# A change to a kernel

A Trainium2 kernel in Tile. Each change is traced through the code before it is run; then its result is given, and at the end why.

## The inputs

From the reference program:

~~~python
kernel_name = 'mk_conv_attn_hybrid_d2_conv_nchw128_c3f0bf'
~~~

The reference program's inputs, by name, type and shape:

~~~text
x: float32 [4, 128, 64, 64]
L0_conv_Wq: float32 [2, 4, 32, 128]
L0_conv_Wk: float32 [2, 4, 32, 128]
L0_conv_Wv: float32 [2, 4, 32, 128]
L0_conv_Wo: float32 [2, 4, 128, 32]
L0_conv_cpe_w: float32 [128, 1, 3, 3]
L0_conv_cpe_b: float32 [128]
L0_conv_ln_g: float32 [1, 128, 1, 1]
L0_conv_ln_b: float32 [1, 128, 1, 1]
L1_attn_W: float32 [384, 128]
L1_attn_b: float32 [384]
L1_ffn_W: float32 [128, 128]
L1_ffn_V: float32 [128, 128]
L1_ffn_gamma: float32 [128]
L1_ffn_beta: float32 [128]
~~~

## The kernel

This version passes the check below. Parts that the changes do not touch are left out, as marked.

~~~python
import math
from contextlib import ExitStack
import concourse.bass as bass
import concourse.tile as tile
from concourse import mybir
from concourse.masks import make_identity
from concourse._compat import with_exitstack
F32 = mybir.dt.float32
BF16 = mybir.dt.bfloat16
AF = mybir.ActivationFunctionType
ALU = mybir.AluOpType
AX = mybir.AxisListType
PSUM = bass.MemoryType.PSUM
P = 128
B, H, W = 4, 64, 64
T = H * W
WS = 16
NB = H // WS
WT = WS * WS
BR, HEADS, HD = 2, 4, 32
KR = 2
BLOCKS = ((0, 6, 0), (6, 10, 4), (10, 16, 8))
BAND = WS * W
NCH = BAND // P
BIG = 1.0e30
LAM = 0.5
SEGS = 128
SEG = T // SEGS
NH = 2 * NB
HSEGS = SEGS // NH
WARM = 11
TOL = 5e-7
TINY, HUGE = 1e-30, 1e30
QROWS = 4
NQT = WS // QROWS
QT = QROWS * WS
QKEY0 = (0, 2, 6, 8)
@with_exitstack
def conv_attn_hybrid(ctx: ExitStack, tc: tile.TileContext, ins: dict, out: bass.AP):
    nc = tc.nc
    fast = ExitStack()
    const = fast.enter_context(tc.tile_pool(name="const", bufs=1))
    dram = fast.enter_context(tc.tile_pool(name="dram", bufs=1, space=bass.MemoryType.DRAM))
    dram4 = fast.enter_context(tc.tile_pool(name="dram4", bufs=4, space=bass.MemoryType.DRAM))
    resd = [dram.tile([P, 2 * NB, BAND // 2], F32, name=f"resd{b}") for b in range(B)]
    def loaded(name, shape, dt=F32, src=None, eng=None):
        t = const.tile(shape, dt, name=name)
        (eng or nc.sync).dma_start(t, ins[name] if src is None else src)
        return t
    ident = const.tile([P, P], F32, name="ident")
    make_identity(nc, ident)
    ones = const.tile([P, P], F32, name="ones")
    nc.vector.memset(ones, 1.0)
    zeros = const.tile([P, P], BF16, name="zeros")
    nc.vector.memset(zeros, 0.0)
    causal = const.tile([P, P], F32, name="causal")
# ... lines 57 to 66 left out
    mhalf = const.tile([P, NCH], F32, name="mhalf")
    nc.vector.memset(mhalf, -0.5)
    ln_g = loaded("ln_g", [P, 1], eng=nc.scalar)
    ln_b = loaded("ln_b", [P, 1], eng=nc.scalar)
    cpe_w = loaded("cpe_w", [P, 9], eng=nc.scalar)
    cpe_b = loaded("cpe_b", [P, 1], eng=nc.scalar)
    wqT = loaded("wqT", [P, BR * P], eng=nc.scalar)
    wkT = loaded("wkT", [P, BR * P], eng=nc.scalar)
    wvT = loaded("wvT", [P, BR * P], eng=nc.scalar)
    mask_k = loaded("mask_k", [P, P], BF16, eng=nc.scalar)
    mask_q = loaded("mask_q", [P, BR * WT], BF16, eng=nc.scalar)
    pad_c = loaded("pad_c", [P, 16], eng=nc.scalar)
    woT = loaded("woT", [P, BR, P], eng=nc.scalar)
    awT = loaded("awT", [P, 3 * P], eng=nc.scalar)
    ab = loaded("ab", [P, 3], eng=nc.scalar)
    abv = loaded("abv", [P, P], src=ins["abv"].partition_broadcast(P), eng=nc.scalar)
    fwT = loaded("fwT", [P, P], eng=nc.scalar)
    fvT = loaded("fvT", [P, P], eng=nc.scalar)
    gamma = loaded("gamma", [P, 1], eng=nc.scalar)
    beta = loaded("beta", [P, 1], eng=nc.scalar)
    nc.vector.tensor_scalar(cpe_w[:, 4:5], cpe_w[:, 4:5], 1.0, None, ALU.add)
    rect = math.sqrt(1.0 + LAM * LAM * (BR - 1))
    nc.vector.tensor_scalar(woT[:, 0], woT[:, 0], 1.0 / rect, None, ALU.mult)
    nc.vector.tensor_scalar(woT[:, 1], woT[:, 1], LAM / rect, None, ALU.mult)
    ab1 = const.tile([P, 2], F32, name="ab1")
    nc.vector.tensor_scalar(ab1, ab[:, :2], 1.0, None, ALU.add)
    dmax = const.tile([P, 16], F32, name="dmax")
    nc.vector.memset(dmax, 1.0)
    dmin = const.tile([P, 16], F32, name="dmin")
    nc.vector.memset(dmin, 1.0)
    v1s = []
    for i in range(2):
        t = const.tile([P, 4, P + 1], F32, name=f"v1_{i}")
        nc.vector.memset(t, 1.0)
        v1s.append(t)
    stats = const.tile([P, B * T // 512, 6], F32, name="stats")
    wx = const.tile([P, B, NH, SEG, HSEGS], F32, name="wx")
    main = ExitStack()
    p1 = main.enter_context(tc.tile_pool(name="p1", bufs=1))
    p2 = main.enter_context(tc.tile_pool(name="p2", bufs=2))
    p3 = main.enter_context(tc.tile_pool(name="p3", bufs=3))
    px = main.enter_context(tc.tile_pool(name="px", bufs=3))
    p6 = main.enter_context(tc.tile_pool(name="p6", bufs=6))
    ps = main.enter_context(tc.tile_pool(name="ps", bufs=8, space=PSUM))
    class InOrder:
        def __init__(self, engine):
            self.engine = engine
        def __getattr__(self, name):
            op = getattr(self.engine, name)
            return lambda *a, **k: tc.keep_in_program_order(op(*a, **k))
    pe, dve, act, pool = map(InOrder, (nc.tensor, nc.vector, nc.scalar, nc.gpsimd))
    def bank():
        return ps.tile([P, 512], F32, tag="bank", name="bank")
    def run(g):
        for _ in g:
            pass
    bands = [(b, wi) for b in range(B) for wi in range(NB)]
    scale = HD ** -0.5
    def measured(pieces, eps):
        n = len(pieces)
        st = p3.tile([P, 4, 6], F32, tag="st", name="st")
        mv = p3.tile([P, 4, 2], F32, tag="mv", name="mv")
        for j, piece in enumerate(pieces):
            dve.bn_stats(st[:, j, :], piece)
        for j in range(n):
            dve.bn_aggr(mv[:, j, :], st[:, j, :])
        rs = p3.tile([P, 4], F32, tag="rs", name="rs")
        pool.tensor_scalar(rs[:, :n], mv[:, :n, 1], eps, 1.0, ALU.add, ALU.mult)
        pool.tensor_tensor(rs[:, :n], rs[:, :n], mhalf[:, :n], ALU.pow)
        return pieces, mv, rs
    def normed(found, tiles, tag):
        pieces, mv, rs = found
        xn = tiles.tile([P, 4, P], F32, tag=tag, name=tag)
        for j, piece in enumerate(pieces):
            dve.tensor_scalar(
                xn[:, j, :], piece, mv[:, j, 0:1], rs[:, j : j + 1], ALU.subtract, ALU.mult
            )
        return xn
    def turned(xn, j0, n):
        tps = bank()
        for j in range(n):
            pe.transpose(tps[:, j * P : (j + 1) * P], xn[:, j0 + j, :], ident)
        return tps
    xin = {}
    ypads = {}
    y2s = {}
    heads = {}
    def load_head(n):
        b, wi = bands[n]
        heads[n] = p1.tile([P, P], F32, tag="head", name="head")
        nc.sync.dma_start(heads[n], ins["xt"][b, wi, :, 0, :])
    def load(n):
        b, wi = bands[n]
        xin[n] = p3.tile([P, NCH, P], F32, tag="xin", name="xin")
        nc.sync.dma_start(xin[n], ins["xt"][b, wi])
    def padded(n):
        if n not in ypads:
            ypads[n] = p2.tile([P, WS + 2, W + 2], F32, tag="ypad", name="ypad")
        return ypads[n]
    def norm_rows(n):
        b, wi = bands[n]
        y = padded(n)
        below = wi < NB - 1
        first, end = (0 if wi == 0 else 1), NCH + below
        def evict(dst, src):
            act.activation(dst, src, AF.Identity, bias=ln_b, scale=ln_g)
        groups = [(0, 4), (4, 8), (8, 9)] if wi == 0 else [(1, 5), (5, end)]
        found = None
        for g in range(len(groups) + 1):
            if g:
                j0, j1 = groups[g - 1]
                xn = normed(found, p2, "xf")
            if g < len(groups):
                found = measured(
                    [xin[n][:, j, :] if j < NCH else heads.pop(n + 1) for j in range(*groups[g])],
                    1e-6,
                )
            if g:
                rows = turned(xn, 0, j1 - j0)[:, : (j1 - j0) * P]
                rows = rows.rearrange("p (r w) -> p r w", w=W)
                k1 = min(2 * j1 + 1, WS + 2)
                evict(y[:, 2 * j0 + 1 : k1, 1 : W + 1], rows[:, : k1 - 2 * j0 - 1, :])
                if j1 > NCH:
                    evict(padded(n + 1)[:, 1:3, 1 : W + 1], rows[:, 2 * (NCH - j0) :, :])
            yield
        ks = slice(1, WS + 1 + below)
        pool.tensor_copy(y[:, ks, 0:1], y[:, ks, 1:2])
        pool.tensor_copy(y[:, ks, W + 1 :], y[:, ks, W : W + 1])
        if wi == 0:
            pool.tensor_copy(y[:, 0, :], y[:, 1, :])
        if below:
            pool.tensor_copy(padded(n + 1)[:, 0, :], y[:, WS, :])
        else:
            pool.tensor_copy(y[:, WS + 1, :], y[:, WS, :])
    def taps(y2, y, c0, width):
        for tap in range(9):
            dy, dx = divmod(tap, 3)
            src = y[:, dy : dy + WS, c0 + dx : c0 + dx + width]
            if tap == 0:
                act.activation(y2, src, AF.Identity, bias=cpe_b, scale=cpe_w[:, 0:1])
            else:
                dve.scalar_tensor_tensor(
                    y2, src, cpe_w[:, tap : tap + 1], y2, ALU.mult, ALU.add
                )
            if tap % 8:
                yield
    def convolve_first():
        y = ypads.pop(0)
        for half in range(2):
            y2w = p2.tile([P, 2, WT], F32, tag="y2w", name="y2w")
            for k in range(2):
                y2 = y2w[:, k, :].rearrange("p (r c) -> p r c", c=WS)
                run(taps(y2, y, (2 * half + k) * WS, WS))
            y2s[0, half] = y2w
    def convolve(n, half):
        y = ypads[n] if half == 0 else ypads.pop(n)
        y2 = p2.tile([P, WS, 2 * WS], F32, tag="y2", name="y2")
        yield from taps(y2, y, half * 2 * WS, 2 * WS)
        y2w = p2.tile([P, 2, WT], F32, tag="y2w", name="y2w")
        act.copy(
            y2w.rearrange("p n (r c) -> p n r c", c=WS),
            y2.rearrange("p r (n c) -> p n r c", c=WS),
        )
        y2s[n, half] = y2w
    def window_inputs(w, n, wj):
        y2 = y2s[n, wj // 2][:, wj % 2, :]
        for name, wT in (("q", wqT), ("k", wkT)):
            pps = bank()
            for br in range(BR):
                pe.matmul(
                    pps[:, br * WT : (br + 1) * WT],
                    wT[:, br * P : (br + 1) * P],
                    y2,
                    start=True,
                    stop=True,
                )
            w[name] = p2.tile([P, BR * WT], F32, tag=name, name=name)
            act.copy(w[name], pps)
            yield
        vps = bank()
        v_sb = p2.tile([P, 3, BR * P], F32, tag="v_sb", name="v_sb")
        for e in range(2):
            pe.matmul(
                vps[:, e * 256 : (e + 1) * 256],
                y2[:, e * P : (e + 1) * P],
                wvT,
                start=True,
                stop=True,
            )
        act.copy(v_sb[:, 0::2, :], vps.rearrange("p (e t) -> p e t", e=2))
        nc.sync.dma_start(v_sb[:64, 1, :], v_sb[64:, 0, :])
        nc.sync.dma_start(v_sb[64:, 1, :], v_sb[:64, 2, :])
        w["v"] = v_sb
        yield
    pieces = [(br, n) for br in range(BR) for n in range(len(BLOCKS))]
    def spans(br, n):
        r0, r1, key0 = BLOCKS[n]
        return slice(br * WT + r0 * WS, br * WT + r1 * WS), br * WT + key0 * WS
    def logits(w):
        sps = [bank() for _ in range(HEADS)]
        for h in range(HEADS):
            rows = slice(h * HD, (h + 1) * HD)
            pe.matmul(sps[h], mask_k[rows], mask_q[rows], start=True, stop=False)
        for br, n in pieces:
            cols, k0 = spans(br, n)
            for h in range(HEADS):
                rows = slice(h * HD, (h + 1) * HD)
                pe.matmul(
                    sps[h][:, cols],
                    w["k"][rows, k0 : k0 + P],
                    w["q"][rows, cols],
                    start=False,
                    stop=(br, n) == pieces[-1],
                )
        for h in range(HEADS):
            es = p2.tile([P, BR * WT], F32, tag=f"es{h}", name=f"es{h}")
            act.activation(es, sps[h], AF.Exp, scale=scale)
            w["es", h] = es
    def weighted(w):
        ops, dps = bank(), bank()
        for h in range(HEADS):
            rows = slice(h * HD, (h + 1) * HD)
            pe.matmul(dps[rows], ones[:, :HD], w["es", h], start=True, stop=True)
        den = p1.tile([P, BR * WT], F32, tag="den", name="den")
        act.copy(den, dps)
        dc = p2.tile([P, 16], F32, tag="dc", name="dc")
        nc.sync.dma_start(dc, den[::HD, :])
        yield
        for br, n in pieces:
            cols, _ = spans(br, n)
            for h in range(HEADS):
                rows = slice(h * HD, (h + 1) * HD)
                c0 = br * P + h * HD
                pe.matmul(
                    ops[rows, cols],
                    w["v"][:, n, c0 : c0 + HD],
                    w["es", h][:, cols],
                    start=(br, n) == pieces[0],
                    stop=(br, n) == pieces[-1],
                )
        o_sb = p1.tile([P, BR * WT], F32, tag="o_sb", name="o_sb")
        act.copy(o_sb, ops)
        dve.tensor_tensor(dc, dc, pad_c, ALU.add)
        rc = p2.tile([P, 16], F32, tag="rc", name="rc")
        dve.reciprocal(rc, dc)
        dve.tensor_tensor(dmax, dmax, dc, ALU.max)
        dve.tensor_tensor(dmin, dmin, dc, ALU.min)
        rd = dram4.tile([HEADS, BR * WT], F32, tag="rd", name="rd")
        nc.sync.dma_start(rd.rearrange("h (a e) -> (h a) e", e=16), rc)
        rden = p1.tile([P, BR * WT], F32, tag="rden", name="rden")
        nc.sync.dma_start(rden, rd.unsqueeze(1).to_broadcast([HEADS, HD, BR * WT]))
        w["o"], w["rden"] = o_sb, rden
        yield
    oTs = {}
    def scaled(n, wj, w):
        if wj == 0:
            oTs[n] = p1.tile([P, BR, WS, W], F32, tag="oT", name="oT")
        pool.tensor_tensor(
            oTs[n][:, :, :, wj * WS : (wj + 1) * WS],
            w["o"].rearrange("p (a r c) -> p a r c", a=BR, c=WS),
            w["rden"].rearrange("p (a r c) -> p a r c", a=BR, c=WS),
            ALU.mult,
        )
    states = {}
    class Half:
        def __init__(self, n, s):
            self.n, self.s = n, s
            self.b, self.hb = bands[n][0], 2 * bands[n][1] + s
    def output0(h):
        oT = oTs[h.n].rearrange("p a r c -> p a (r c)")
        h.x = px.tile([P, 4, P], F32, tag="x1", name="x1")
        yps = bank()
        for j in range(4):
            t = slice((4 * h.s + j) * P, (4 * h.s + j + 1) * P)
            for br in range(BR):
# ... lines 342 to 347 left out
                )
        dve.tensor_tensor(
            h.x,
            yps.rearrange("p (j c) -> p j c", c=P),
# ... lines 352 to 354 left out
        if h.s == 1:
            del oTs[h.n], xin[h.n]
    def measure(h):
        h.found = measured([h.x[:, j, :] for j in range(4)], 1e-5)
    def norm(h):
        h.xn = normed(h.found, p3, "xn")
    def turn(h):
        h.xl = p2.tile([P, 512], F32, tag="xl", name="xl")
        act.copy(h.xl, turned(h.xn, 0, 4))
    def feature(h, m):
        zps = bank()
        pe.matmul(zps, awT[:, m * P : (m + 1) * P], h.xl, start=True, stop=True)
        low = p2.tile([P, 512], F32, tag="low", name="low")
        act.activation(low, zps, AF.Exp, bias=ab[:, m : m + 1])
        f = p2.tile([P, 512], F32, tag=f"f{m}", name=f"f{m}")
        dve.tensor_scalar(low, low, 1.0, None, ALU.min)
        dve.scalar_tensor_tensor(f, zps, ab1[:, m : m + 1], low, ALU.add, ALU.max)
        return f
    def queries(h):
        h.qT = feature(h, 0)
    def keys(h):
        h.kT = feature(h, 1)
    def values(h):
# ... lines 378 to 386 left out
        h.v1 = v1s[h.s]
        dve.tensor_tensor(
            h.v1[:, :, :P],
            vvps.rearrange("p (j d) -> p j d", d=P),
# ... lines 391 to 393 left out
    def turn_keys(h):
        tps = bank()
        for j in range(4):
            pe.transpose(tps[:, j * P : (j + 1) * P], h.kT[:, j * P : (j + 1) * P], ident)
        h.k1 = p2.tile([P, 512], F32, tag="k1", name="k1")
        act.copy(h.k1, tps)
    def scores(h):
        aps = bank()
        for j in range(4):
            c = slice(j * P, (j + 1) * P)
            pe.matmul(aps[:, c], h.kT[:, c], h.qT[:, c], start=True, stop=True)
        h.aT = p2.tile([P, 4, P], F32, tag="aT", name="aT")
        dve.tensor_tensor(
            h.aT,
            aps.rearrange("p (j d) -> p j d", d=P),
            causal.unsqueeze(1).to_broadcast([P, 4, P]),
            ALU.mult,
        )
    def accumulate(h):
        h.states = [states.get(h.b)]
        for e in range(2):
# ... lines 415 to 421 left out
            for d in ds:
                new = p6.tile([P, P + 1], F32, tag="state", name="state")
                if h.states[-1] is None:
                    dve.tensor_copy(new, d)
                else:
                    dve.tensor_tensor(new, h.states[-1], d, ALU.add)
                h.states.append(new)
        states[h.b] = h.states.pop()
    def attend(h, e):
        nps = bank()
# ... lines 432 to 444 left out
        rd = p3.tile([P, 2, 1], F32, tag="rd", name="rd")
        dve.tensor_scalar(rd, nv[:, :, P:], 1e-6, None, ALU.add)
        dve.reciprocal(rd, rd)
        for i in range(2):
            x = h.x[:, 2 * e + i, :]
            dve.scalar_tensor_tensor(x, nv[:, i, :P], rd[:, i, :], x, ALU.mult, ALU.add)
    def keep(h):
        rs = p1.tile([P, SEG, HSEGS], F32, tag="rs_o", name="rs_o")
        act.copy(rs, turned(h.x, 0, 4).rearrange("p (k s) -> p s k", s=SEG))
        nc.sync.dma_start(resd[h.b][:, h.hb], rs.rearrange("p s k -> p (s k)"))
    def turn_last(h):
        h.xl = p2.tile([P, 512], F32, tag="xl2", name="xl2")
        act.copy(h.xl, turned(h.xn, 0, 4))
    def product(h):
        wps = bank()
        pe.matmul(wps, fwT, h.xl, start=True, stop=True)
        act.copy(wx[:, h.b, h.hb], wps.rearrange("p (k s) -> p s k", s=SEG))
        dve.bn_stats(
            stats[:, h.b * NH + h.hb, :], wx[:, h.b, h.hb].rearrange("p s k -> p (s k)")
        )
    def layer1(n, last):
        a, c = Half(n, 0), Half(n, 1)
        y, z = last
        order = [
            (keep, z), (norm, z), None,
            (product, y), None,
            (output0, a), (measure, a), None,
            (turn_last, z), None,
            (output0, c), (norm, a), (measure, c), None,
            (turn, a), None,
            (product, z), (norm, c), None,
            (queries, a), None,
            (keys, a), None,
            (turn, c), None,
            (values, a), None,
            (queries, c), None,
            (scores, a), None,
            (keys, c), None,
            (turn_keys, a), None,
            (values, c), None,
            (accumulate, a), None,
            (turn_keys, c), None,
            (attend, a, 0), None,
            (attend, a, 1), (measure, a), None,
            (scores, c), (keep, a), (norm, a), None,
            (accumulate, c), None,
            (turn_last, a), (attend, c, 0), None,
            (attend, c, 1), (measure, c), None,
        ]
        for what in order:
            if what is None:
                yield
            elif what[1] is not None:
                what[0](*what[1:])
        halves[n] = a, c
    halves = {}
    def layer1_end(y, z):
        norm(z)
        product(y)
        yield
        keep(z)
        turn_last(z)
        yield
        product(z)
    places = [(n, wj) for n in range(len(bands)) for wj in range(NB)]
    def front(n):
        yield from norm_rows(n)
        if bands[n][1]:
            yield
        for half in range(2):
            yield from convolve(n, half)
            yield
    load(0)
    load_head(1)
    load(1)
    run(norm_rows(0))
    convolve_first()
    windows = {0: {}}
    run(window_inputs(windows[0], 0, 0))
    ahead, behind = iter(()), iter(())
    steps = {4, 7, 8, 9, *range(11, 24), 0, 1, 2}
    def between(i, gap):
        nonlocal ahead
        next(behind, None)
        if i < len(places):
            n, wj = places[i]
            if 6 * wj + gap in steps:
                next(ahead, None)
            if (wj, gap) == (0, 2):
                run(ahead)
                ahead = front(n + 1) if n + 1 < len(bands) else iter(())
    for i in range(len(places) + 2):
        if i < len(places):
            n, wj = places[i]
            if wj == 0 and n + 1 < len(bands) and bands[n + 1][1] < NB - 1:
                load_head(n + 2)
            logits(windows[i])
        if 2 <= i:
            m, wjm = places[i - 2]
            scaled(m, wjm, windows.pop(i - 2))
            if wjm == NB - 1:
                run(behind)
                behind = layer1(m, halves.pop(m - 1, (None, None)))
        between(i, 0)
        if i < len(places) and wj == 1 and n + 2 < len(bands):
            load(n + 2)
        sums = weighted(windows[i - 1]) if 1 <= i <= len(places) else iter(())
        for gap in (1, 2):
            next(sums, None)
            between(i, gap)
        run(sums)
        inputs = iter(())
        if i + 1 < len(places):
            windows[i + 1] = {}
            inputs = window_inputs(windows[i + 1], *places[i + 1])
        for gap in (3, 4, 5):
            next(inputs, None)
            between(i, gap)
        run(inputs)
    run(behind)
    run(layer1_end(*halves.pop(len(bands) - 1)))
    main.close()
    sp = fast.enter_context(tc.tile_pool(name="sp", bufs=1))
    rec = ExitStack()
    ring = rec.enter_context(tc.tile_pool(name="ring", bufs=3))
    ps_r = rec.enter_context(tc.tile_pool(name="ps_r", bufs=3, space=PSUM))
    ps_m = rec.enter_context(tc.tile_pool(name="ps_m2", bufs=2, space=PSUM))
    res = sp.tile([P, B, NH, SEG, HSEGS], F32, name="res")
# ... lines 573 to 576 left out
    mv = sp.tile([P, 2], F32, name="mv")
    nc.vector.bn_aggr(mv, stats.rearrange("p n s -> p (n s)"))
    sc = sp.tile([P, 1], F32, name="sc")
    nc.gpsimd.tensor_scalar(sc, mv[:, 1:2], 1e-5, 1.0, ALU.add, ALU.mult)
    nc.gpsimd.tensor_tensor(sc, sc, mhalf[:, :1], ALU.pow)
    nc.vector.tensor_tensor(sc, sc, gamma, ALU.mult)
    shift = sp.tile([P, 1], F32, name="shift")
    nc.vector.tensor_tensor(shift, mv[:, 0:1], sc, ALU.mult)
    nc.vector.tensor_tensor(shift, beta, shift, ALU.subtract)
    NG = 2
    GB = B // NG
    GC = GB * SEGS
    def seeded(g, s):
        bk = ps_r.tile([P, 512], F32, tag=f"bank{g}", name=f"bank{g}")
        nc.vector.tensor_scalar(
            bk[:, :GC].rearrange("p (b n k) -> p b n k", n=NH, k=HSEGS),
            wx[:, g * GB : (g + 1) * GB, :, s, :],
            sc,
            shift,
            ALU.mult,
            ALU.add,
        )
        return bk[:, :GC]
    idle = sp.tile([P, 1], F32, name="idle")
    nc.scalar.activation(idle, ones[:, :1], AF.Sigmoid)
    for g in range(NG):
        for _ in range(3):
            bk = ps_r.tile([P, 512], F32, tag=f"bank{g}", name=f"bank{g}")
# ... lines 605 to 607 left out
    warm = [sp.tile([P, GB, SEGS + 1], F32, name=f"warm{g}") for g in range(NG)]
    spare = [sp.tile([P, GB, SEGS + 1], F32, name=f"spare{g}") for g in range(NG)]
    for g in range(NG):
        nc.gpsimd.memset(warm[g][:, :, 0:1], 0.0)
    for s in range(SEG - WARM, SEG):
        for g in range(NG):
            z = seeded(g, s)
            now, was = (warm[g], spare[g]) if (SEG - 1 - s) % 2 == 0 else (spare[g], warm[g])
            if s > SEG - WARM:
                nc.tensor.matmul(
# ... lines 618 to 623 left out
    for s in range(SEG):
        ys = ring.tile([P, B * SEGS], F32, tag="ys", name="ys")
# ... lines 626 to 631 left out
        ot = ring.tile([P, B, NH, HSEGS], F32, tag="ot", name="ot")
# ... lines 633 to 636 left out
    okc = sp.tile([P, NG + 1], F32, name="okc")
    for g in range(NG):
        d = sp.tile([P, GB, SEGS], F32, tag="d", name="d", bufs=2)
# ... lines 640 to 648 left out
    okp = ps_m.tile([P, 512], F32, tag="bank", name="bank")
    nc.tensor.matmul(okp[:1, : NG + 1], ones[:, :1], okc, start=True, stop=True)
    oks = sp.tile([1, 1], F32, name="oks")
    nc.vector.tensor_reduce(oks, okp[:1, : NG + 1], AX.X, ALU.add)
    bad = sp.tile([1, 1], mybir.dt.int32, name="bad")
# ... lines 654 to 660 left out
def general(ctx: ExitStack, tc: tile.TileContext, ins: dict, out: bass.AP):
    nc = tc.nc
    const = ctx.enter_context(tc.tile_pool(name="gconst", bufs=1))
    ident = const.tile([P, P], F32, name="ident")
    make_identity(nc, ident)
    ident16 = const.tile([P, P], BF16, name="ident16")
    nc.vector.tensor_copy(ident16, ident)
    ones = const.tile([P, P], F32, name="ones")
    nc.vector.memset(ones, 1.0)
    mean_col = const.tile([P, 1], F32, name="mean_col")
    nc.vector.memset(mean_col, 1.0 / P)
    center = const.tile([P, P], F32, name="center")
    nc.vector.tensor_scalar(center, ident, -1.0 / P, None, ALU.add)
    causal = const.tile([P, P], F32, name="causal")
# ... lines 675 to 684 left out
    eps6 = const.tile([P, 1], F32, name="eps6")
    nc.vector.memset(eps6, 1e-6)
    eps5 = const.tile([P, 1], F32, name="eps5")
    nc.vector.memset(eps5, 1e-5)
    def loaded(name, shape, dt=F32, src=None, eng=None):
        t = const.tile(shape, dt, name=name)
        (eng or nc.sync).dma_start(t, ins[name] if src is None else src)
        return t
    wqT = loaded("wqT", [P, BR * P])
    wkT = loaded("wkT", [P, BR * P])
    wvT = loaded("wvT", [P, BR * P])
    ln_b = loaded("ln_b", [P, 1])
    ln_g = loaded("ln_g", [P, P], src=ins["ln_g"].rearrange("p o -> (p o)").partition_broadcast(P))
    cpe_w = loaded("cpe_w", [P, 9])
    cpe_b = loaded("cpe_b", [P, 1])
    band = const.tile([P, NQT, 4, P], BF16, name="band")
# ... lines 701 to 703 left out
    pad_top = loaded("pad_top", [P, NQT], eng=nc.scalar)
    woT = loaded("woT", [P, 2, P], src=ins["wo2T"], eng=nc.scalar)
    awT = loaded("awT", [P, 3 * P], eng=nc.scalar)
    ab = loaded("ab", [P, 3], eng=nc.scalar)
    abv = loaded("abv", [P, P], src=ins["abv"].partition_broadcast(P), eng=nc.scalar)
    fwT = loaded("fwT", [P, P], eng=nc.scalar)
    fvT = loaded("fvT", [P, P], eng=nc.scalar)
    gamma = loaded("gamma", [P, 1], eng=nc.scalar)
    beta = loaded("beta", [P, 1], eng=nc.scalar)
    nc.vector.tensor_scalar(cpe_w[:, 4:5], cpe_w[:, 4:5], 1.0, None, ALU.add)
    rect = math.sqrt(1.0 + LAM * LAM * (BR - 1))
    nc.vector.tensor_scalar(woT[0:64], woT[0:64], 1.0 / rect, None, ALU.mult)
    nc.vector.tensor_scalar(woT[64:128], woT[64:128], LAM / rect, None, ALU.mult)
    qbd = []
    for i in range(2):
        t = const.tile([P, BR, NQT, HEADS, QT], F32, name=f"qbd{i}")
        nc.gpsimd.memset(t, 0.0)
        qbd.append(t)
    res = const.tile([P, B, T], F32, name="res")
    rs3 = const.tile([P, B, T // P], F32, name="rs3")
    stats = const.tile([P, B * T // 512, 6], F32, name="stats")
    awTc = const.tile([P, 3 * P], F32, name="awTc")
    fwTc = const.tile([P, P], F32, name="fwTc")
    fwc = const.tile([P, P], F32, name="fwc")
    main = ExitStack()
    p2 = main.enter_context(tc.tile_pool(name="g_p2", bufs=2))
    p3 = main.enter_context(tc.tile_pool(name="g_p3", bufs=3))
    ps_s = main.enter_context(tc.tile_pool(name="g_ps_s", bufs=2, space=PSUM))
    ps_t = main.enter_context(tc.tile_pool(name="g_ps_t", bufs=2, space=PSUM))
    ps_m = main.enter_context(tc.tile_pool(name="g_ps_m", bufs=4, space=PSUM))
    def bank(pool=ps_m, tag="bank"):
        return pool.tile([P, 512], F32, tag=tag, name=tag)
# ... lines 736 to 743 left out
    def spread(rstd, n, rows, pool):
        diag = pool.tile([P, 512], F32, tag="diag", name="diag")
        for j in range(n):
            nc.gpsimd.tensor_scalar(
                diag[:, j * P : (j + 1) * P], ident, rstd[j], 1.0, ALU.mult, ALU.mult
            )
        bc = bank()
        nc.tensor.matmul(bc[:, : n * P], rows, diag[:, : n * P], start=True, stop=True)
        return bc
    def rstd_of(vps, rstd, n, eps):
        std = p2.tile([P, 16], F32, tag="std", name="std")
        nc.scalar.activation(std[:, :n], vps[:, :n], AF.Sqrt, bias=eps)
        nc.vector.reciprocal(rstd, std[:, :n])
    def variance(vps, at, src, n, keep=None):
        cps = bank()
        nc.tensor.matmul(cps[:, : n * P], center, src, start=True, stop=True)
        if keep is not None:
            nc.vector.tensor_copy(keep, cps[:, : n * P])
        sq = p2.tile([P, 512], F32, tag="sq", name="sq")
        nc.scalar.activation(sq[:, : n * P], cps[:, : n * P], AF.Square)
# ... lines 764 to 771 left out
    def norm_band(b, wi):
        x_t = p2.tile([P, WS + 2, W], F32, tag="x_t", name="x_t")
# ... lines 774 to 778 left out
        if hi < r1:
            nc.sync.dma_start(x_t[:, WS + 1 :, :], ins["x"][b, :, H - 1 : H, :])
        xf = x_t.rearrange("p r w -> p (r w)")
        ypad = p2.tile([P, WS + 2, W + 2], F32, tag="ypad", name="ypad")
        vps = bank()
        xc = p2.tile([P, 3, 384], F32, tag="xc", name="xc")
        for g in range(3):
            variance(vps, 3 * g, xf[:, g * 384 : (g + 1) * 384], 3, keep=xc[:, g, :])
        rstd = p2.tile([P, 16], F32, tag="rstd", name="rstd")
        rstd_of(vps, rstd[:, :9], 9, eps6)
# ... lines 789 to 803 left out
    def window_inputs(wj, ypad, qb):
        y2 = p2.tile([P, WT], F32, tag="y2", name="y2")
        y2v = y2.rearrange("p (r c) -> p r c", c=WS)
        for tap in range(9):
            dy, dx = divmod(tap, 3)
            src = ypad[:, dy : dy + WS, wj * WS + dx : wj * WS + dx + WS]
            if tap == 0:
                nc.vector.tensor_scalar(
                    y2v, src, cpe_w[:, 0:1], cpe_b, ALU.mult, ALU.add
                )
            else:
                nc.vector.scalar_tensor_tensor(
                    y2v, src, cpe_w[:, tap : tap + 1], y2v, ALU.mult, ALU.add
                )
        qps = bank()
        kps = bank()
        for br in range(BR):
            cols = slice(br * WT, (br + 1) * WT)
            nc.tensor.matmul(qps[:, cols], wqT[:, br * P : (br + 1) * P], y2, start=True, stop=True)
            nc.tensor.matmul(kps[:, cols], wkT[:, br * P : (br + 1) * P], y2, start=True, stop=True)
        for h in range(HEADS):
            rows = slice(h * HD, (h + 1) * HD)
            for br in range(BR):
                o, i = qb[rows, br, :, h, :], qps[rows, br * WT : (br + 1) * WT]
                i = i.rearrange("p (a q) -> p a q", q=QT)
                if br == 0:
                    nc.vector.tensor_copy(o, i)
                else:
                    nc.scalar.copy(o, i)
        k_sb = p2.tile([P, BR, WT], F32, tag="k_sb", name="k_sb")
        nc.scalar.copy(k_sb.rearrange("p a t -> p (a t)"), kps)
        v_sb = p2.tile([P, NQT, BR * P], F32, tag="v_sb", name="v_sb")
        for half in range(2):
            vps = bank()
            for e in range(2):
                k0 = QKEY0[2 * half + e] * WS
                nc.tensor.matmul(
                    vps[:, e * 256 : (e + 1) * 256], y2[:, k0 : k0 + P], wvT, start=True, stop=True
                )
            nc.scalar.copy(v_sb[:, 2 * half : 2 * half + 2, :].rearrange("p a t -> p (a t)"), vps)
        den = p2.tile([P, NQT, 4], F32, tag="den", name="den")
        nm = p2.tile([P, NQT, 4], F32, tag="nm", name="nm")
        return dict(qb=qb, k_sb=k_sb, v_sb=v_sb, den=den, nm=nm, attnT=[])
    def attend(w, a):
# ... lines 848 to 852 left out
        for i in range(4):
            br, pr = divmod(i, 2)
            nc.tensor.matmul(
                sps[:, i * P : (i + 1) * P],
# ... lines 857 to 862 left out
        mx = p3.tile([P, 4], F32, tag="mx", name="mx")
# ... lines 864 to 867 left out
        es = p3.tile([P, 4, P], F32, tag="es", name="es")
# ... lines 869 to 878 left out
    def turn(w, es):
        tps = bank(ps_t, "tps")
        for i in range(4):
            nc.tensor.transpose(tps[:, i * P : (i + 1) * P], es[:, i, :], ident)
        at = p3.tile([P, 4, P], F32, tag="at", name="at", bufs=5)
        nc.vector.tensor_copy(at.rearrange("p i q -> p (i q)"), tps)
        w["attnT"].append(at)
    def window_output(b, wi, wj, x_t, w):
        den, nm, v_sb, attnT = w["den"], w["nm"], w["v_sb"], w["attnT"]
        e0 = p2.tile([P, NQT, 4], F32, tag="e0", name="e0")
# ... lines 889 to 894 left out
        for half in range(2):
            aps = bank()
            for e in range(2):
                a = 2 * half + e
                for i in range(4):
                    c0 = e * 256 + i * 64
                    nc.tensor.matmul(
                        aps[:, c0 : c0 + 64],
                        attnT[a][:, i, :],
                        v_sb[:, a, i * 64 : (i + 1) * 64],
# ... lines 905 to 908 left out
            o_sb = p2.tile([P, 8, HD], F32, tag="o_sb", name="o_sb")
            for g in range(2):
                rows = slice(g * 64, (g + 1) * 64)
                r = den[rows, 2 * half : 2 * half + 2, :].rearrange("p a i -> p (a i)")
                nc.vector.tensor_tensor(
                    o_sb[rows],
# ... lines 915 to 918 left out
            for e in range(2):
                a = 2 * half + e
                nc.tensor.transpose(
                    oTps[:, a * P : (a + 1) * P],
# ... lines 923 to 925 left out
        oT = p2.tile([P, 2, NQT, QT], F32, tag="oT", name="oT")
        nc.scalar.copy(oT, oTps.rearrange("p (a g q) -> p g a q", g=2, q=QT))
        yps = bank()
        for g in range(2):
            nc.tensor.matmul(
                yps[:, :WT],
                woT[:, g, :],
                oT[:, g].rearrange("p a q -> p (a q)"),
                start=g == 0,
                stop=g == 1,
            )
        cols = slice(wj * WS, (wj + 1) * WS)
        nc.vector.tensor_tensor(
            res[:, b, wi * BAND : (wi + 1) * BAND].rearrange("p (r c) -> p r c", c=W)[:, :, cols],
            yps[:, :WT].rearrange("p (r c) -> p r c", c=WS),
            x_t[:, 1 : WS + 1, cols],
            ALU.add,
        )
    running = {}
    def linear_attention(b, wi):
# ... lines 946 to 950 left out
        rstd = p2.tile([P, 16], F32, tag="rstd", name="rstd")
        rstd_of(vps, rstd[:, :8], 8, eps5)
        yield
        for s in range(2):
            t0 = wi * BAND + s * 512
            tok = res[:, b, t0 : t0 + 512]
            bc = spread([rstd[:, 4 * s + j : 4 * s + j + 1] for j in range(4)], 4, ones, p2)
            xl = p2.tile([P, 512], F32, tag="xl", name="xl")
            nc.vector.tensor_tensor(xl, tok, bc, ALU.mult)
            qk = []
            for m in range(2):
                zps = bank()
                nc.tensor.matmul(zps, awTc[:, m * P : (m + 1) * P], xl, start=True, stop=True)
                low = p2.tile([P, 512], F32, tag="low", name="low")
                nc.vector.tensor_scalar(low, zps, ab[:, m : m + 1], 0.0, ALU.add, ALU.min)
                f = p2.tile([P, 512], F32, tag=f"f{m}", name=f"f{m}")
# ... lines 967 to 969 left out
                qk.append(f)
            yield
            qT, kT = qk
            v1 = p2.tile([P, 4, P + 1], F32, tag="v1", name="v1")
# ... lines 974 to 988 left out
            )
            yield
            ktps = bank(ps_t, "tps")
            for j in range(4):
                nc.tensor.transpose(ktps[:, j * P : (j + 1) * P], kT[:, j * P : (j + 1) * P], ident)
            k1 = p2.tile([P, 512], F32, tag="k1", name="k1")
# ... lines 995 to 999 left out
            aT = p2.tile([P, 4, P], F32, tag="aT", name="aT")
# ... lines 1001 to 1005 left out
            )
            yield
            yps = bank(ps_t, "tps")
            for j in range(4):
# ... lines 1010 to 1018 left out
                new = p2.tile([P, P + 1], F32, tag="state", name="state")
                if state is None:
                    nc.vector.tensor_copy(new, dps[:, : P + 1])
                else:
                    nc.vector.tensor_tensor(new, state, dps[:, : P + 1], ALU.add)
                state = new
                rd = p3.tile([P, 1], F32, tag="rd", name="rd")
                nc.vector.tensor_scalar(rd, nps[:, P : P + 1], 1e-6, None, ALU.add)
                nc.vector.reciprocal(rd, rd)
                yt = p2.tile([P, P], F32, tag="yt", name="yt")
                nc.vector.tensor_scalar(yt, nps[:, :P], rd, None, ALU.mult)
                nc.tensor.transpose(yps[:, c], yt, ident)
            nc.vector.tensor_tensor(tok, tok, yps, ALU.add)
            yield
        running[b] = state
        vps = bank()
# ... lines 1035 to 1037 left out
        rstd_of(vps, rs3[:, b, 8 * wi : 8 * wi + 8], 8, eps5)
        yield
        for s in range(2):
            t0 = wi * BAND + s * 512
            j0 = 8 * wi + 4 * s
            bc = spread([rs3[:, b, j0 + j : j0 + j + 1] for j in range(4)], 4, ones, p2)
            xl = p2.tile([P, 512], F32, tag="xl", name="xl")
            nc.vector.tensor_tensor(xl, res[:, b, t0 : t0 + 512], bc, ALU.mult)
            wps = bank()
            nc.tensor.matmul(wps, fwTc, xl, start=True, stop=True)
            nc.vector.bn_stats(stats[:, (b * T + t0) // 512, :], wps)
            yield
    bands = [(b, wi) for b in range(B) for wi in range(H // WS)]
    places = [(n, wj) for n in range(len(bands)) for wj in range(W // WS)]
    normed = {0: norm_band(*bands[0])}
    windows = {0: window_inputs(0, normed[0][1], qbd[0])}
    behind = iter(())
    late = None
    for g in range(NQT * len(places) + 1):
        i, a = divmod(g, NQT)
        done = late and (*late, windows[late[0]]["es"])
        if i < len(places):
            attend(windows[i], a)
            late = (i, a)
        if done:
            di, da, es = done
            turn(windows[di], es)
            if da == NQT - 1:
                n, wj = places[di]
                window_output(*bands[n], wj, normed[n][0], windows.pop(di))
                if wj == W // WS - 1:
                    for _ in behind:
                        pass
                    behind = linear_attention(*bands[n])
        if i < len(places):
            n, wj = places[i]
            if a == 1 and wj == 1 and n + 1 < len(bands):
                normed[n + 1] = norm_band(*bands[n + 1])
            if a == 1 and i + 1 < len(places):
                m, wjm = places[i + 1]
                windows[i + 1] = window_inputs(wjm, normed[m][1], qbd[(i + 1) % 2])
            next(behind, None)
    for _ in behind:
        pass
    main.close()
    sp = ctx.enter_context(tc.tile_pool(name="g_sp", bufs=2))
    ps_r = ctx.enter_context(tc.tile_pool(name="g_ps_r", bufs=2, space=PSUM))
    ps_m = ctx.enter_context(tc.tile_pool(name="ps_m2", bufs=2, space=PSUM))
    mv = sp.tile([P, 2], F32, name="mv")
    nc.vector.bn_aggr(mv, stats.rearrange("p n s -> p (n s)"))
    sc = sp.tile([P, 1], F32, name="sc")
    nc.scalar.activation(sc, mv[:, 1:2], AF.Sqrt, bias=eps5)
    nc.vector.reciprocal(sc, sc)
    nc.vector.tensor_tensor(sc, sc, gamma, ALU.mult)
    shift = const.tile([P, 1], F32, name="shift")
    nc.vector.tensor_tensor(shift, mv[:, 0:1], sc, ALU.mult)
    nc.vector.tensor_tensor(shift, beta, shift, ALU.subtract)
    nc.vector.tensor_scalar(fwc, fwc, sc, None, ALU.mult)
    wps = ps_m.tile([P, 512], F32, tag="bank", name="bank")
    nc.tensor.transpose(wps[:, :P], fwc, ident)
    fws = const.tile([P, P], F32, name="fws")
    nc.vector.tensor_copy(fws, wps[:, :P])
    NB = T // P
    def inputs_of(tb):
        diag = sp.tile([P, 512], F32, tag="diag", name="diag")
# ... lines 1103 to 1111 left out
        bc = ps_m.tile([P, 512], F32, tag="bank", name="bank")
        nc.tensor.matmul(bc, ones, diag, start=True, stop=True)
        xl = sp.tile([P, P, B], F32, tag="xl", name="xl")
# ... lines 1115 to 1121 left out
        rps = ps_r.tile([P, P, B], F32, tag="rps", name="rps")
# ... lines 1123 to 1133 left out
    for tb in range(NB):
        rps = nxt
        if tb + 1 < NB:
            nxt = inputs_of(tb + 1)
        ys = sp.tile([P, P, B], F32, tag="ys", name="ys", bufs=3)
# ... lines 1139 to 1145 left out
        ot = sp.tile([P, B, SEG, P // SEG], F32, tag="ot", name="ot")
# ... lines 1147 to 1172 left out
def _masks():
    import numpy as np
    keys = np.zeros((HEADS, HD, P), np.float32)
    for k in range(P):
        keys[:, k // WS, k] = 1.0
        keys[:, 8 + k % WS, k] = 1.0
    queries = np.zeros((HEADS, HD, BR, WT), np.float32)
    pad = np.zeros((1, BR, WT), np.float32)
    for r0, r1, key0 in BLOCKS:
        for q in range(r0 * WS, r1 * WS):
            r, c = divmod(q, WS)
            for i in range(8):
                queries[:, i, :, q] = 0.0 if abs(key0 + i - r) <= KR else -BIG
            for j in range(WS):
                queries[:, 8 + j, :, q] = 0.0 if abs(j - c) <= KR else -BIG
# ... lines 1188 to 1190 left out
    return keys.reshape(P, P), queries.reshape(P, BR * WT), np.tile(pad.reshape(HD, 16), (HEADS, 1))
def kernel(**inputs):
# ... lines 1193 to 1196 left out
    def get(name):
        return np.asarray(inputs[name])
# ... lines 1199 to 1231 left out
    for name, a in arrays.items():
        a = np.ascontiguousarray(a)
        sent[f"in_{name}"] = a
        ins[name] = nc.dram_tensor(
            f"in_{name}", a.shape, mybir.dt.from_np(a.dtype), kind="ExternalInput"
        ).ap()
    out = nc.dram_tensor("out_0", (SEG, P, B, SEGS), F32, kind="ExternalOutput").ap()
# ... lines 1239 to 1243 left out
~~~

## The check

Each version is built for the chip and then run in the instruction-level simulator with its race detector on. The run must end, and the outputs must be finite and agree with the reference within bounds. A version can fail by a data race, a semaphore race, a deadlock, NaN or inf, wrong values, a read of memory that it has not written, or a refusal by the build. The simulator fills memory that was never written with NaN and refuses most reads of bytes that still belong to an earlier tile. Tile gives a tile its slot at its first write; tiles of one tag take their slots in the order in which the code first writes them, while other ready work may be reordered; a deadlock over slots is found when the kernel is built.

## Change 1, to the kernel above

~~~diff
--- before.py
+++ after.py
@@ -173,15 +173,15 @@
         groups = [(0, 4), (4, 8), (8, 9)] if wi == 0 else [(1, 5), (5, end)]
         found = None
         for g in range(len(groups) + 1):
-            if g:
-                j0, j1 = groups[g - 1]
-                xn = normed(found, p2, "xf")
+            before = found
             if g < len(groups):
                 found = measured(
                     [xin[n][:, j, :] if j < NCH else heads.pop(n + 1) for j in range(*groups[g])],
                     1e-6,
                 )
             if g:
+                j0, j1 = groups[g - 1]
+                xn = normed(before, p2, "xf")
                 rows = turned(xn, 0, j1 - j0)[:, : (j1 - j0) * P]
                 rows = rows.rearrange("p (r w) -> p r w", w=W)
                 k1 = min(2 * j1 + 1, WS + 2)
@@ -198,30 +198,26 @@
             pool.tensor_copy(padded(n + 1)[:, 0, :], y[:, WS, :])
         else:
             pool.tensor_copy(y[:, WS + 1, :], y[:, WS, :])
-    def taps(y2, y, c0, width):
+    def taps(y2, y, c0, width, each):
         for tap in range(9):
             dy, dx = divmod(tap, 3)
             src = y[:, dy : dy + WS, c0 + dx : c0 + dx + width]
             if tap == 0:
                 act.activation(y2, src, AF.Identity, bias=cpe_b, scale=cpe_w[:, 0:1])
             else:
-                dve.scalar_tensor_tensor(
-                    y2, src, cpe_w[:, tap : tap + 1], y2, ALU.mult, ALU.add
-                )
-            if tap % 8:
+                dve.scalar_tensor_tensor(y2, src, cpe_w[:, tap : tap + 1], y2, ALU.mult, ALU.add)
+            if tap % each == 0:
                 yield
-    def convolve_first():
-        y = ypads.pop(0)
-        for half in range(2):
-            y2w = p2.tile([P, 2, WT], F32, tag="y2w", name="y2w")
-            for k in range(2):
-                y2 = y2w[:, k, :].rearrange("p (r c) -> p r c", c=WS)
-                run(taps(y2, y, (2 * half + k) * WS, WS))
-            y2s[0, half] = y2w
+    def convolve_first(wj):
+        half, k = divmod(wj, 2)
+        if k == 0:
+            y2s[0, half] = p2.tile([P, 2, WT], F32, tag="y2w", name="y2w")
+        y2 = y2s[0, half][:, k, :].rearrange("p (r c) -> p r c", c=WS)
+        run(taps(y2, ypads[0], wj * WS, WS, 8))
     def convolve(n, half):
         y = ypads[n] if half == 0 else ypads.pop(n)
         y2 = p2.tile([P, WS, 2 * WS], F32, tag="y2", name="y2")
-        yield from taps(y2, y, half * 2 * WS, 2 * WS)
+        yield from taps(y2, y, half * 2 * WS, 2 * WS, 1 + half)
         y2w = p2.tile([P, 2, WT], F32, tag="y2w", name="y2w")
         act.copy(
             y2w.rearrange("p n (r c) -> p n r c", c=WS),
@@ -306,6 +302,7 @@
                 )
         o_sb = p1.tile([P, BR * WT], F32, tag="o_sb", name="o_sb")
         act.copy(o_sb, ops)
+        yield
         dve.tensor_tensor(dc, dc, pad_c, ALU.add)
         rc = p2.tile([P, 16], F32, tag="rc", name="rc")
         dve.reciprocal(rc, dc)
@@ -466,8 +463,8 @@
         a, c = Half(n, 0), Half(n, 1)
         y, z = last
         order = [
-            (keep, z), (norm, z), None,
-            (product, y), None,
+            (keep, z), None,
+            (norm, z), (product, y), None,
             (output0, a), (measure, a), None,
             (turn_last, z), None,
             (output0, c), (norm, a), (measure, c), None,
@@ -486,10 +483,10 @@
             (turn_keys, c), None,
             (attend, a, 0), None,
             (attend, a, 1), (measure, a), None,
-            (scores, c), (keep, a), (norm, a), None,
-            (accumulate, c), None,
-            (turn_last, a), (attend, c, 0), None,
-            (attend, c, 1), (measure, c), None,
+            (scores, c), (keep, a), None,
+            (accumulate, c), (norm, a), None,
+            (attend, c, 0), None,
+            (turn_last, a), (attend, c, 1), (measure, c), None,
         ]
         for what in order:
             if what is None:
@@ -507,32 +504,26 @@
         yield
         product(z)
     places = [(n, wj) for n in range(len(bands)) for wj in range(NB)]
-    def front(n):
-        yield from norm_rows(n)
-        if bands[n][1]:
-            yield
-        for half in range(2):
-            yield from convolve(n, half)
-            yield
+    def front():
+        for n in range(1, len(bands)):
+            yield from norm_rows(n)
+            if bands[n][1]:
+                yield
+            for half in range(2):
+                yield from convolve(n, half)
+                yield
     load(0)
     load_head(1)
     load(1)
     run(norm_rows(0))
-    convolve_first()
+    convolve_first(0)
     windows = {0: {}}
     run(window_inputs(windows[0], 0, 0))
-    ahead, behind = iter(()), iter(())
-    steps = {4, 7, 8, 9, *range(11, 24), 0, 1, 2}
+    ahead, behind = front(), iter(())
     def between(i, gap):
-        nonlocal ahead
+        if i < len(places) and (i % NB or gap in (0, 5)) and (i or gap):
+            next(ahead, None)
         next(behind, None)
-        if i < len(places):
-            n, wj = places[i]
-            if 6 * wj + gap in steps:
-                next(ahead, None)
-            if (wj, gap) == (0, 2):
-                run(ahead)
-                ahead = front(n + 1) if n + 1 < len(bands) else iter(())
     for i in range(len(places) + 2):
         if i < len(places):
             n, wj = places[i]
@@ -541,11 +532,12 @@
             logits(windows[i])
         if 2 <= i:
             m, wjm = places[i - 2]
-            scaled(m, wjm, windows.pop(i - 2))
             if wjm == NB - 1:
                 run(behind)
                 behind = layer1(m, halves.pop(m - 1, (None, None)))
         between(i, 0)
+        if 2 <= i:
+            scaled(m, wjm, windows.pop(i - 2))
         if i < len(places) and wj == 1 and n + 2 < len(bands):
             load(n + 2)
         sums = weighted(windows[i - 1]) if 1 <= i <= len(places) else iter(())
@@ -553,6 +545,8 @@
             next(sums, None)
             between(i, gap)
         run(sums)
+        if i < NB - 1:
+            convolve_first(i + 1)
         inputs = iter(())
         if i + 1 < len(places):
             windows[i + 1] = {}
~~~

### Trace

1. Hunks in order.
- `norm_rows`: `measured` of group g is now issued before `normed` of group g-1; tags st, mv, rs (p3, 3 slots), xf (p2).
- `taps` gains `each`; yields change. `convolve_first(wj)` does one window and reads `ypads[0]` without a pop; tags y2w, ypad (p2, 2 slots). `convolve` passes `1 + half`.
- `weighted`: a third yield after `act.copy(o_sb, ops)`.
- `layer1`: norm, product and turn_last shift by one step; tags xn, xl2, st/mv/rs.
- `front()` becomes one generator over all bands; `between` has a new stepping rule and steps `ahead` before `behind`.
- `scaled` moves after `between(i, 0)`; tags oT, o_sb, rden (p1, 1 slot).
- `convolve_first(i + 1)` is called for i = 0, 1, 2.

2. Yield counts of `front`. `taps` with each=1 yields at all 9 taps; each=2 yields at taps 0, 2, 4, 6, 8, so 5. `norm_rows` yields len(groups)+1: 4 for wi=0; 3 for other bands plus the `if bands[n][1]` yield, also 4. Per band: 4 + 9 + 1 + 5 + 1 = 20. Steps granted: an i with i % NB = 0 gives gaps 0 and 5, so 2; the three others give 6 each; total 20. At i=0 gap 0 is skipped by `(i or gap)`, so the first period has 19. The counts agree, with a shift of one.

3. Schedule of front(n+1) in period n (i0 = 4n).
- (i0, gap 5): `measured` of group 0.
- (i0+1, gaps 0-2): remaining norm steps and, for wi>0, the pad copies.
- (i0+1, gap 3): half 0 tap 0 (for wi=0 preceded by the pad copies). Taps 1, 2 at gaps 4, 5; taps 3-8 in i0+2.
- (i0+3, gap 0): `y2w` copy, `y2s[n+1, 0]`.
- (i0+3, gaps 1-5): half 1, taps 0 to 8.
- (i0+4, gap 0): `y2s[n+1, 1]`, step 20.

`y2s[n+1, 0]` is first read by `window_inputs` at i0+3 after gap 2; `y2s[n+1, 1]` at i0+5. Both keys exist. For n+1 = 15, step 20 falls at i=60 < 64. `xin[n+1]` comes from `load(n + 2)` at i0-3; `heads.pop(n + 2)` occurs at (i0+1, gap 0), after `load_head(n + 2)` at i0. No missing key.

4. y2w slots (2). First writes: A = `y2s[0,0]` before the loop, B = `y2s[0,1]` at i=1, C at (3, gap 0), D at (4, gap 0). A's last read is window 1's inputs at i=0; B's is window 3's inputs at i=2, after `convolve_first(3)` of the same trip. C takes A's slot, D takes B's. In steady state `y2s[n,1]` is last read at i0+2 and replaced at i0+4. Each k half is written by tap 0 before its window reads it. Closed.

5. ypad slots (2). Does keeping `ypads[0]` longer collide with a third tile? `norm_rows(0)` writes ypad0 and, through `evict(padded(n + 1)[:, 1:3, ...])`, ypad1. Band 1 has wi=1, below true, end=9, groups [(1,5),(5,9)]. Steps: g=0 at (0, gap 5), g=1 at (1, gap 0), g=2 at (1, gap 1). At g=2, j1=9 > NCH=8, so `evict(padded(2)[:, 1:3, 1 : W + 1], ...)` is the first write of ypad2, on ACT, at (1, gap 1). It needs a slot: ypad0 or ypad1 must be released.

6. Remaining readers at that point. ypad0: `convolve_first(2)` is issued after `run(sums)` at i=1, that is after gap 2, and `convolve_first(3)` at i=2. Both begin with `act.activation(y2, src, AF.Identity, bias=cpe_b, ...)` reading `ypads[0]`. ypad1: `convolve(1, 0)` tap 0 at (1, gap 3) and `convolve(1, 1)` tap 0 at (3, gap 1), also on ACT. Every ACT call here goes through `act`, wrapped in `tc.keep_in_program_order`, and the Trainium skill, "PSUM — Partial Sum Buffer", states that the ScalarE queue is strict FIFO. So the ypad2 evict waits for a release, and either release waits for an ACT instruction kept behind that evict. In the passing version `ypads.pop(0)` and all of band 0's taps come before front(1), so only two ypads are ever live. Here three are live: a cycle over slots, independent of timing.

7. Does Python fail before scheduling? `scaled` for wjm=3 now follows `between(i, 0)`, where the fresh `behind` runs only `(keep, z)`. Gap 1 runs `(norm, z), (product, y)`, gap 2 runs `output0(a)`, which reads `oTs[m]` after `scaled` at gap 0 of i=4m+5. `output0(c)` with `del oTs[h.n], xin[h.n]` is step 5, gap 4 of the same trip, before `scaled(m+1, 0)` at i=4m+6 allocates the single oT slot. `xin[m]` is not used by `front` after period m-1. `layer1` still has 24 steps for 24 gaps. Part of `output0` is left out. No key error follows from the printed lines.

8. `weighted`: gap 1 reaches the first yield, gap 2 the new one, `run(sums)` finishes and sets `w["o"], w["rden"]`. `scaled` of window i-2 sits before `weighted(windows[i - 1])` writes the single o_sb and rden slots. The order holds.

9. st/mv/rs (3 slots), period n with layer1(n-1) started at (i0+1, gap 0). Before it: c.found of the previous layer1, measured at (i0, gap 5), is read by `(norm, z)` at (i0+1, gap 1). Front group 0 is measured at (i0, gap 5), group 1 at (i0+1, gap 0), then group 0 is normed. Live at that moment: group 0, c.found, group 1, which is three. For wi=0 a third group is measured at (i0+1, gap 1) after group 0 was released, with c.found and group 1 live: three again. a.found from `(measure, a)` at step 20 is normed at step 22. It fits exactly; no further cycle here.

10. xl2 (2 slots): a's is written at step 24, read by `product(y)` at step 2; z's is written at step 4, read at step 7. xn (3 slots): at most two or three live. `(turn_last, a)` still follows `(norm, a)`. Closed.

11. Weighing. The ypad cycle of steps 5 and 6 arises at i=1 on every schedule and is a slot deadlock, found when the kernel is built. Nothing earlier stops the trace, and no value fault is reachable ahead of it. The forecast is a deadlock.

Verdict before the run: it deadlocks (chance of passing: 5 in 100).

### Result

The version deadlocked.

~~~text
DeadlockException: Deadlock detected!
Tile xin_907 (needed by I-908, InstDMACopy from kernel.py::161) is waiting for a slot of tag 'xin' (without tag= or offset=, a tile's tag is its name) of pool 'p3' (bufs=3); all of that tag's slots are held by xin_149, xin_153, xin_394.
Tile head_2130 (needed by I-2131, InstDMACopy from kernel.py::157) is waiting for a slot of tag 'head' (without tag= or offset=, a tile's tag is its name) of pool 'p1' (bufs=1); all of that tag's slots are held by head_722.
Tile ypad_417 (needed by I-418, InstActivation from kernel.py::116) is waiting for a slot of tag 'ypad' (without tag= or offset=, a tile's tag is its name) of pool 'p2' (bufs=2); all of that tag's slots are held by ypad_155, ypad_216.
If the tiles on a line above must be live at the same time, raise bufs= for their tag or give some of them another tag.
  line 1233, in kernel: with tile.TileContext(nc) as tc:
~~~

## Trying a fix

Steps 5 and 6 found it: ypad_417 is band 2's tile, needed by I-418, the ACT evict, while ypad_155 and ypad_216 hold both slots. The xin_907 and head_2130 lines are later loads stalled behind it. Band 0's taps must precede that evict.

~~~diff
--- before.py
+++ after.py
@@ -546,6 +546,7 @@
             between(i, gap)
         run(sums)
-        if i < NB - 1:
-            convolve_first(i + 1)
+        if i == 0:
+            for k in range(1, NB):
+                convolve_first(k)
         inputs = iter(())
         if i + 1 < len(places):
~~~

All taps of band 0 are now issued in trip 0, before the evict at (1, gap 1), so ypad_155 can be released without passing that evict. No buffer is added. y2s[0, 1] takes the second y2w slot one trip earlier; its replacement still comes at i=4, after window 3's inputs. The three mv and rs slots stay exactly full at i0+1, and left-out lines could hide a second fault, but a pass is likely. Chance of passing: 85 in 100.

The patched version passed the check.

The run confirms that issuing band 0's taps before band 2's evict ends the deadlock; the patched version was not run on a chip. The forecast's "All taps of band 0 are now issued in trip 0" is false: `convolve_first(0)` precedes the loop. The patch cures the fault but gives up spreading windows 2 and 3 over trips 1 and 2. For windows 2 and 3, the end of trip 0, after `run(inputs)`, also precedes the evict; window 1's taps must stay ahead of that trip's `window_inputs`.

## Why change 1 failed

The rule comes from the code and the message: a slot is freed only after its tile's last access, read or write, so a first write must not wait for an access that `keep_in_program_order` holds behind it on the same engine. In the original kernel `convolve_first()` issued all of band 0's taps before front(1) began, so no reader of `ypads[0]` stood behind the first write of the third `ypad` tile. The repair restores the part of that order that matters.

On a chip. The build stops while the instructions are being ordered, so no program exists and nothing reaches a chip.

The trace in hindsight. Steps 5 and 6 decided it. Two details are false, and neither touches the verdict. Step 1 says that `product` shifts by one step, but `(product, y)` stays at step 2 of `layer1`; `norm` and one `turn_last` move. Step 3 places `heads.pop` at (i0+1, gap 0), but for a band with wi=0 it comes with group (8, 9), at gap 1.

Step 7 rested partly on left-out lines of `output0`. Step 9's finding that three slots suffice for st, mv and rs is borne out: the patched version leaves those tags in `p3` with its three slots, and it was built and passed. The trace named no second fault, and the run showed none.

To carry over. When a change defers the readers of a tile whose tag has few slots, list the live tiles of that tag at each first write, including the early write into the next band's tile. Check whether a remaining reader, or an instruction that it depends on, sits behind that write on an engine kept in program order.
